# A change to a kernel

A Trainium2 kernel in raw Bass. Each change is traced through the code before it is run; then its result is given, and at the end why.

## The inputs

From the reference program:

~~~python
kernel_name = 'mk_prb_d4_jaxref_r8_578ae8'
~~~

The reference program's inputs, by name, type and shape:

~~~text
L0_attn_x: float32 [8, 512, 128]
L0_attn_Wq: float32 [128, 128]
L0_attn_bq: float32 [128]
L0_attn_Wk: float32 [128, 128]
L0_attn_bk: float32 [128]
L0_attn_Wv: float32 [128, 128]
L0_attn_bv: float32 [128]
L0_attn_temperature: float32 [16, 1, 1]
L0_ffn_w_gate: int32 [384, 128]
L0_ffn_w_up: int32 [384, 128]
L0_ffn_w_down: int32 [128, 384]
L1_attn_Wq: float32 [128, 128]
L1_attn_bq: float32 [128]
L1_attn_Wk: float32 [128, 128]
L1_attn_bk: float32 [128]
L1_attn_Wv: float32 [128, 128]
L1_attn_bv: float32 [128]
L1_attn_Wo: float32 [128, 128]
L1_attn_bo: float32 [128]
L1_ffn_r1_w: float32 [64, 134]
L1_ffn_r1_b: float32 [64]
L1_ffn_r2_w: float32 [32, 64]
L1_ffn_w_up: float32 [32, 512, 128]
L1_ffn_w_down: float32 [32, 128, 256]
L1_ffn_a_up: float32 [16, 256, 128]
L1_ffn_a_down: float32 [16, 128, 128]
L2_attn_Wq: float32 [128, 128]
L2_attn_Wk: float32 [128, 128]
L2_attn_Wv: float32 [128, 128]
L2_attn_Wm1: float32 [32, 128]
L2_attn_bm1: float32 [32]
L2_attn_Wm2: float32 [16, 32]
L2_attn_bm2: float32 [16]
L2_attn_Wproj: float32 [128, 128]
L2_attn_Wfc: float32 [512, 128]
L2_attn_Wcp: float32 [128, 512]
L2_ffn_w_g: float32 [8, 128]
L2_ffn_c_fc: float32 [8, 128, 512]
L2_ffn_c_proj: float32 [8, 512, 128]
L3_attn_Wq: float32 [128, 128]
L3_attn_Wk: float32 [128, 128]
L3_attn_Wv: float32 [128, 128]
L3_attn_Wb: float32 [128, 4]
L3_attn_conv_q_w: float32 [128, 4]
L3_attn_conv_k_w: float32 [128, 4]
L3_attn_conv_v_w: float32 [128, 4]
L3_attn_ms_w3: float32 [128, 3]
L3_attn_ms_w15: float32 [128, 15]
L3_attn_ms_w31: float32 [128, 31]
L3_attn_kernel_mix_w: float32 [96, 32]
L3_attn_channel_mixer_w: float32 [128, 128]
L3_attn_fusion_w1: float32 [140, 256]
L3_attn_fusion_b1: float32 [256]
L3_attn_fusion_w2: float32 [256, 12]
L3_attn_fusion_b2: float32 [12]
L3_attn_o_norm_w: float32 [32]
L3_attn_Wo: float32 [128, 128]
L3_ffn_v_first: float32 [4, 256, 128]
L3_ffn_capital_shares: float32 [3]
L3_ffn_ln1_w: float32 [128]
L3_ffn_ln1_b: float32 [128]
L3_ffn_ln2_w: float32 [128]
L3_ffn_ln2_b: float32 [128]
L3_ffn_Wr: float32 [128, 128]
L3_ffn_Wv: float32 [128, 128]
L3_ffn_Wo: float32 [128, 128]
L3_ffn_Ws: float32 [128, 128]
L3_ffn_K_rwkv: float32 [2, 128, 512]
L3_ffn_V_rwkv: float32 [2, 512, 128]
L3_ffn_conf_rwkv: float32 [2, 128]
L3_ffn_W1: float32 [128, 128]
L3_ffn_W2: float32 [128, 128]
L3_ffn_W3: float32 [128, 128]
L3_ffn_conf_trans: float32 [128]
L3_ffn_w_diff: float32 [128]
L3_ffn_W_aff: float32 [128, 3]
L3_ffn_W_bridge: float32 [128, 128]
~~~

## The kernel

This version passes the check below. Parts that the changes do not touch are left out, as marked.

~~~python
import itertools
from contextlib import ExitStack
import numpy as np
import concourse.bass as bass
from concourse import mybir
F32 = mybir.dt.float32
I32 = mybir.dt.int32
U32 = mybir.dt.uint32
BF16 = mybir.dt.bfloat16
F16 = mybir.dt.float16
ALU = mybir.AluOpType
ACT = mybir.ActivationFunctionType
# ... lines 13 to 15 left out
NTOK = NB * T
H0 = 16
HD = C // H0
EPS = 1e-5
class Core:
    def __init__(self, nc, ctx):
        self.nc, self.ctx, self.sems = nc, ctx, []
    def sb(self, name, shape, dt=F32):
        return self.ctx.enter_context(self.nc.sbuf_tensor(name, shape, dt))
    def ps(self, name, shape, dt=F32):
        return self.ctx.enter_context(self.nc.psum_tensor(name, shape, dt))
    def sem(self, name):
        self.sems.append(self.nc.alloc_semaphore(name))
# ... lines 29 to 35 stand in the diff
        m = v.bn_stats(g.stats[:, n].rearrange("p s k -> p (s k)"),
                       src[:, b, 2 * n - b * R:2 * n - b * R + 2].rearrange("p s c -> p c s"))
    return m
def layer_norm(nc, g, tag, src, dst, dst_T, scale=1.0, bias=None, by_row=False, ahead=None):
    ctx = ExitStack()
    with ctx:
        k = Core(nc, ctx)
        stats = g.stats
        var, std, rstd = (k.sb(f"ln{tag}_{n}", [128, NB * R // 2, 2]) for n in ("var", "std", "rstd"))
        ps = k.ps(f"ln{tag}_ps", [128, 3, T])
        var_ready, std_ready, rstd_ready, xn_ready, last_ready, turned, copied = (g.sem(f"ln{tag}_{n}") for n in (
            "var_ready", "std_ready", "rstd_ready", "xn_ready", "last_ready", "turned", "copied"))
        def normalise(eng, b, r):
# ... lines 49 to 55 stand in the diff
                    ahead(sp)
            @block.vector
            def _(v):
                v.tensor_scalar(var[:], stats[:, :, :, 2:3].rearrange("p n s o -> p n (s o)"),
                                1.0 / C, EPS, ALU.mult, ALU.add).then_inc(var_ready, 1)
                v.wait_ge(std_ready, 1)
                v.reciprocal(rstd[:], std[:]).then_inc(rstd_ready, 1)
                v.drain()
                for b in range(NB):
                    for r in range(R - 1):
                        m = normalise(v, b, r)
                    m.then_inc(xn_ready, 1)
            @block.gpsimd
# ... lines 69 to 125 left out
def attention0(nc, g, w, ahead):
    ctx = ExitStack()
    with ctx:
# ... lines 129 to 138 left out
        FIRST = 2
        NSP = 2 * 3 * 16
        temp_bk = k.sb("a0_temp_bk", [128, C])
        parts_next = k.sb("a0_parts_next", [128, 3, 2 * T], BF16)
        c1 = ExitStack()
        with c1:
            k1 = Core(nc, c1)
            KV = k1.sb("a0_KV", [128, 2, 2 * T])
            rest = k1.sb("a0_rest", [128, 2, 2 * T])
            parts = [k1.sb("a0_parts", [128, 3, 2 * T], BF16), parts_next]
            ps = [k1.ps(f"a0_proj{i}", [128, 3, T]) for i in range(2)]
            S = {n: g.sem(f"a0p_{n}") for n in (
# ... lines 151 to 157 stand in the diff
                    sp.wait_ge(S["parts_ready"], 1)
                    spill_left(sp, rows_k[0], parts[0][:, :, 0:T], spilled)
                    spill_right(sp, rows_v[0], parts[0][:, :, T:2 * T], spilled)
                    sp.wait_ge(spilled, NSP)
                    load(sp, 0, 0)
                @block.tensor
                def _(pe):
                    pe.wait_ge(g.a0_loaded, 7 * 16)
                    for b in range(FIRST):
                        s = b % 2
                        xr = g.XT[:, b].rearrange("c (r p) -> c r p", r=R)
                        for n, W in enumerate((Wk, Wv)):
# ... lines 170 to 173 left out
                def _(v):
# ... lines 175 to 195 left out
                    for b in range(FIRST):
                        second(b)
                        if b + 1 < FIRST:
# ... lines 199 to 201 left out
                def _(a):
# ... lines 203 to 206 left out
                    first(0)
                    for b in range(FIRST):
                        s = b % 2
                        a.wait_ge(S["projected"], b + 1)
                        a.activation(QT[:, b], ps[s][:, 2].rearrange("c (r p) -> c r p", r=R), ACT.Identity,
                                     bias=bq[:]).then_inc(S["q_read"], 1)
                        a.wait_ge(S["second_rest"], b + 1)
                        a.copy(parts[b][:, 1], rest[:, s]).then_inc(S["second_cast"], 1)
                        if b + 1 < FIRST:
                            first(b + 1)
                @block.gpsimd
                def _(pool):
# ... lines 219 to 224 stand in the diff
        QS = k.sb("a0_QS", [C, R, 4 * 128])
        E = k.sb("a0_E", [128, NE, 2, T])
        nmax, Z, rZ = (k.sb(f"a0_{n}", [128, 2, 2, 2, 2]) for n in ("nmax", "Z", "rZ"))
        ps_s = [k.ps(f"a0_scores{i}", [128, 2, T]) for i in range(3)]
        ps_turns = [k.ps(f"a0_turn{i}", [128, T]) for i in range(2)]
        KV, rest = k.sb("a0_KV_next", [128, 2 * T]), k.sb("a0_rest_next", [128, 2 * T])
        parts = parts_next
        S = {n: g.sem(f"a0_{n}") for n in (
            "scores_ready", "max_ready", "exp_ready", "scale_ready", "used", "added",
            "k_made", "k_read", "v_made", "kv_ready", "q_made", "q_read", "parts_ready", "spilled")}
        def unit(u):
            rd, n = divmod(u, 4)
            i, rr = divmod(rd, 2)
            r1, q = divmod(n, 2)
            return rd, i, 2 * rr + r1, r1, q
        def batches(body):
            for b in range(NB):
                body(b, b % 2, b > 0)
        def bank(b, u):
            return ps_s[(b * NU + u) % 3]
        def out_bank(b):
# ... lines 246 to 252 stand in the diff
                for b in range(1, NB):
                    n = b - FIRST + 1
                    if n > 0:
                        sp.wait_ge(S["parts_ready"], n)
                    spill_left(sp, rows_k[b], parts[:, :, 0:T], S["spilled"])
                    spill_right(sp, rows_v[b], parts[:, :, T:2 * T], S["spilled"])
                    sp.wait_ge(S["spilled"], b * NSP)
                    if n > 0:
                        sp.wait_ge(S["scores_ready"], (b - 1) * NU)
                    load(sp, b, b % 2)
            @block.gpsimd
            def _(pool):
                for b in range(FIRST, NB):
                    n = b - FIRST + 1
# ... lines 267 to 276 left out
                    pool.tensor_copy(parts[:, 2], rest[:]).then_inc(S["parts_ready"], 1)
            @block.vector
            def _(v):
# ... lines 280 to 299 left out
                def take_k(n):
                    ps_p = next_bank(n - 1)
                    v.wait_ge(S["k_made"], n)
                    if n > 1:
                        v.wait_ge(S["parts_ready"], n - 1)
# ... lines 305 to 315 left out
                def body(b, s, has_prev):
                    for u in range(NU):
# ... lines 318 to 324 left out
                        if u == 13 and b + FIRST < NB:
                            take_k(b + 1)
                        if u == 19 and b + FIRST < NB:
# ... lines 328 to 332 left out
            def _(a):
                def body(b, s, has_prev):
                    for u in range(NU):
                        rd, i, r, r1, q = unit(u)
                        if u == 25 and b + FIRST < NB:
                            a.wait_ge(S["q_made"], b + 1)
                            a.activation(QT[:, b + FIRST], next_bank(b)[:].rearrange("c (r p) -> c r p", r=R), ACT.Identity,
# ... lines 340 to 349 left out
            def _(pe):
# ... lines 351 to 376 left out
                def next_rows(b, u):
                    ps_p, x = next_bank(b), g.XT[:, b + FIRST]
# ... lines 379 to 400 left out
                def body(b, s, has_prev):
                    for u in range(NU):
                        scores(b, s, u, has_prev)
                        if u >= 8:
                            if u == 8 and has_prev:
                                if b - 1 + FIRST < NB:
# ... lines 407 to 412 left out
                        if b + FIRST < NB:
# ... lines 414 to 416 left out
                    for part in range(4):
                        outputs(NB - 1, 1, rd, part)
def ffn0(nc, g, w, ahead):
    NH = 3
    ctx = ExitStack()
    with ctx:
        k = Core(nc, ctx)
        wi = g.f0_weights
        wf = [k.sb(f"f0_wf{n}", [C, NH * 128]) for n in range(3)]
        sig = k.sb("f0_sig", [128, NH, T])
        Hd = k.sb("f0_H", [128, 2, NH, T])
        ps_g = k.ps("f0_g", [128, NH, T])
# ... lines 429 to 435 stand in the diff
            @block.vector
            def _(v):
                v.wait_ge(g.f0_loaded, 48)
                for n in range(3):
                    v.tensor_copy(wf[n][:], wi[n][:])
                v.drain()
                for n in range(3):
                    m = v.tensor_scalar(wf[n][:], wf[n][:], float(np.float32(1.0 / 127.0)), None, ALU.mult)
                m.then_inc(S["weights"], 1)
                def add(b):
                    v.wait_ge(S["out"], b + 1)
                    xb = g.X[:, b].rearrange("p r c -> p (r c)")
# ... lines 448 to 507 left out
    S = {n: g.sem(f"a1p_{n}") for n in ("projected", "evicted", "v_done", "v_read", "mixed", "rotated", "rested", "cast")}
# ... lines 509 to 610 left out
def attend1(nc, g, A, P, batches, move, ahead, Y, got, weight):
    SCALE = float(1.0 / np.sqrt(HD))
    KR = HD * TERMS
    max_rows, V1, nmax, maxT, max_rest, max_parts, OZ, rZ, rZw, S = (P[n] for n in (
        "max_rows", "V1", "nmax", "maxT", "max_rest", "max_parts", "OZ", "rZ", "rZw", "sems"))
# ... lines 616 to 621 left out
    with ctx:
# ... lines 623 to 644 left out
                if later(m, u)[0] < NMH:
                    next_slot("first", *later(m, u))
                if u == TURN:
                    next_slot("turn", m)
                if u == SPREAD and m:
                    next_slot("spread", m)
        next_slot("turn", NMH)
        next_slot("spread", NMH)
        next_slot("project", NMH)
        def slot_bank(n):
            return ps_f[n % 2]
        def unit(u):
# ... lines 657 to 663 stand in the diff
                    sp.wait_ge(S["max_split"], m + 1)
                    if m:
                        sp.wait_ge(S["max_moved"], m * 32)
                    sp.dma_start(max_rows.rearrange("n p s -> p n s"), max_parts[:]).then_inc(S["max_spilled"], 16)
                    sp.wait_ge(S["max_spilled"], m * 16 + 16)
                    for x in range(2):
                        sp.dma_start(Qh[64 * x + KR:64 * x + KR + 3, s, 4 * hf:4 * hf + 4],
                                     max_rows.rearrange("n (x p r) s -> x n p (r s)", x=2, r=R)[x]
                                     ).then_inc(S["max_moved"], 16)
                if opens:
                    max_to_rows(0, 0, 0)
                for b in batches:
# ... lines 676 to 998 left out
    v.drain()
    v.tensor_tensor(f, f, slot, ALU.add)
    v.drain()
    v.tensor_scalar(f, f, -1.0, None, ALU.add)
    v.drain()
    v.tensor_copy(idx_put, f)
    v.drain()
def turn_rows(nc, g, tag, src, dst, E, beside=None):
    ctx = ExitStack()
    with ctx:
        k = Core(nc, ctx)
        ps = [k.ps(f"{tag}_turned{i}", [E, T]) for i in range(3)]
# ... lines 1011 to 1017 stand in the diff
                    if b >= 3:
                        pe.wait_ge(read_v if b % 2 == 0 else read_a, (b - 3) // 2 + 1)
                    for r in range(R):
                        m = pe.transpose(ps[b % 3][:, r * 128:(r + 1) * 128], src[:, b, r], g.ident[:])
                    m.then_inc(turned, 1)
            @block.scalar
            def _(a):
                for b in range(0, NB, 2):
                    a.wait_ge(turned, b + 1)
                    out, in_ = spread(b)
                    a.copy(out, in_).then_inc(read_a, 1)
            @block.vector
# ... lines 1030 to 1038 left out
def route1(nc, g, w, tops, idx_put, idx_get, ahead, A, weights, weights_loaded, rows):
# ... lines 1040 to 1043 left out
    with ctx:
# ... lines 1045 to 1055 left out
        with c1:
            k1 = Core(nc, c1)
            r1a, r1b = k1.sb("f1_r1a", [C, 64]), k1.sb("f1_r1b", [6, 64])
            b1, r2 = k1.sb("f1_b1", [64, 1]), k1.sb("f1_r2", [64, NE])
            stats = k1.sb("f1_stats", [128, NT, 6])
            bst = k1.sb("f1_bst", [128, NT // 2, 2, 3])
            tmp = k1.sb("f1_tmp", [128, NT, C])
            stT = k1.sb("f1_stT", [6, 2, T])
            hT = k1.sb("f1_hT", [64, 2, T])
            ps_h = [k1.ps(f"f1_ps_h{i}", [64, T]) for i in range(2)]
            ps_t = [k1.ps(f"f1_ps_t{i}", [6, T]) for i in range(2)]
            ps_l = [k1.ps(f"f1_ps_l{i}", [128, R, NE]) for i in range(2)]
            S = {n: g.sem(f"f1_{n}") for n in ("loaded", "abs_ready", "sums", "roots", "stats_ready", "turned", "stT_ready",
# ... lines 1069 to 1075 stand in the diff
                        sp.dma_start(t[:], w[n]).then_inc(S["loaded"], 16)
                    ahead(sp)
                @block.vector
                def _(v):
                    def col(n, ts=slice(0, NT)):
                        return stats[:, ts, n:n + 1].rearrange("p t o -> p (t o)")
                    def moment(n):
                        return bst[:, :, :, n:n + 1].rearrange("p n s o -> p (n s o)")
                    for n in range(NT // 2):
                        v.bn_stats(bst[:, n].rearrange("p s k -> p (s k)"), xn[:, 2 * n:2 * n + 2].rearrange("p s c -> p c s"))
                    v.drain()
                    v.tensor_copy(col(0), moment(1))
                    v.tensor_tensor(q[:], moment(1), moment(1), ALU.mult)
# ... lines 1089 to 1160 left out
                        hidden(b)
                        if b:
                            logits(b - 1)
                    logits(NB - 1)
        SH = [128, NT, NE]
        J = projection1(nc, g, k, weights, weights_loaded, rows)
        product, evict, cast, mix, rotate, remain, add_v, spill, landed = (J[n] for n in (
            "product", "evict", "cast", "mix", "rotate", "remain", "add_v", "spill", "landed"))
        EARLY = 9
        c2 = ExitStack()
        with c2:
            k2 = Core(nc, c2)
# ... lines 1173 to 1179 stand in the diff
                    v.drain()
                    v.tensor_tensor(P[:], P[:], bc(q[:], SH), ALU.subtract).then_inc(sub, 1)
                    v.wait_ge(ex, 1)
                    v.tensor_reduce(sum4[:], P[:].rearrange("p t (n l) -> p t l n", l=4), AX.X, ALU.add)
                    v.drain()
                    v.tensor_reduce(sum2[:], sum4[:].rearrange("p t (m l) -> p t m l", l=2), AX.X, ALU.add)
                    v.drain()
                    v.tensor_reduce(q[:], sum2[:], AX.X, ALU.add)
                    v.drain()
                    v.reciprocal(tops[0][:], q[:])
                    v.wait_ge(weights_loaded, 4 * 16)
                    add_v(v, 0)
# ... lines 1192 to 1220 left out
        with c3:
# ... lines 1222 to 1231 left out
            turn_rows(nc, g, "f1_score", P[:].rearrange("p (b r) e -> p b r e", r=R), ST, NE, first_rotation)
            SQ, eqm = (k3.sb(f"f1_{n}", [128, LQ]) for n in ("SQ", "eqm"))
            pre, D = (room[:, 2 * n:2 * n + 2].rearrange("p b t -> p (b t)") for n in range(2))
            D_tok = room[:, 4:6].rearrange("p b t -> p (b t)").rearrange("p (b r e) -> p b r e", b=NB, r=R)
            fold, before = k3.sb("f1_fold", [128, 128]), k3.sb("f1_before", [128, 128])
            base = k3.sb("f1_base", [128, 1])
            fold_half, cnt_half = k3.sb("f1_fold_half", [128, 128], F16), k3.sb("f1_cnt_half", [128, 1], F16)
            cand = k3.sb("f1_cand", [128, 1], I32)
            cnt, need, off = (k3.sb(f"f1_{n}", [128, 1]) for n in ("cnt", "need", "off"))
            ps_c = k3.ps("f1_ps_c", [128, 4])
            ps_d = k3.ps("f1_ps_d", [128, 2, R, 128])
            small = ps_d[:, 0, 0].bitcast(I32)
# ... lines 1244 to 1250 stand in the diff
                        sp.dma_start(SQ[32 * p:32 * p + 32], ST[:, 2 * p:2 * p + 2].rearrange("e b t -> e (b t)")
                                     ).then_inc(S["spread"], 16)
                    for t, n in ((fold, "fold"), (before, "before"), (base, "L1_base")):
                        sp.dma_start(t[:], w[n]).then_inc(S["spread"], 16)
                    spill(sp, 0)
                    spill(sp, 1)
                    landed(sp, 0)
                    A["load"](sp, 0, 0, 0)
                    A["load"](sp, 0, 0, 1)
                    A["load_v"](sp, 0, 0)
                    spill(sp, 2)
                    landed(sp, 1)
# ... lines 1263 to 1397 left out
def experts1(nc, g, E, ye, stored):
    NE, CAP = 32, int(1.25 * NTOK / 32)
    HALF = CAP // 2
    NL = NL1
    ctx = ExitStack()
    with ctx:
        k = Core(nc, ctx)
        xe, rows_loaded = E["xe"], E["rows_loaded"]
        up, down, aup, adown = E["up"], E["down"], E["aup"], E["adown"]
        xT = k.sb("f1_xT", [C, 2, CAP])
        sg = k.sb("f1_sg", [128, 2, 3, CAP])
        hd = k.sb("f1_hd", [128, 2, 3, CAP])
        ps_x = k.ps("f1_ps_x", [C, 2, 512])
        ps_g = k.ps("f1_ps_g", [128, 2, 512])
# ... lines 1412 to 1418 stand in the diff
                for e in range(NL, NE):
                    sp.wait_ge(S["x_turned"], e - NL + 1)
                    sp.dma_start(xe[:, e % NL], rows[e]).then_inc(rows_loaded[e % NL], 16)
                    sp.wait_ge(S["gu_done"], e - NL + 1)
                    E["load_up"](sp, e)
                    sp.wait_ge(S["y_done"], e - NL + 1)
                    E["load_down"](sp, e)
                    if e % 2:
                        E["load_adapter"](sp, e // 2)
            @block.tensor
            def _(pe):
                def turn(e):
# ... lines 1431 to 1578 left out
def route2(nc, g, w, tops, idx_put, mix, consts, loaded, scatter_first):
# ... lines 1580 to 1584 left out
    with ctx:
# ... lines 1586 to 1589 left out
        eq, rest = k.sb("f2_eq", [128, NT, NE]), k.sb("f2_rest", [128, NT, NE])
        slot = k.sb("f2_slot", [128, 2, NT])
        q, gap = k.sb("f2_q", [128, NT]), k.sb("f2_gap", [128, NT])
        wg, rev, base, less = consts
        less16, same16, ones16 = (k.sb(f"f2_{n}", [128, 128], BF16) for n in ("less16", "same16", "ones16"))
        LT = k.sb("f2_LT", [128, QUADS, R, 128])
        hit16 = k.sb("f2_hit16", [128, NB, R, KE], BF16)
        sum16 = k.sb("f2_sum16", [128, NB, KE], BF16)
        valid, posn = k.sb("f2_valid", [128, NT, KE]), k.sb("f2_posn", [128, NT, KE])
        hid = k.sb("a2_hid", [32, 2, T])
        ps_h = [k.ps(f"a2_ps_h{i}", [32, T]) for i in range(2)]
        ps_x = [k.ps(f"a2_ps_x{i}", [C, T]) for i in range(4)]
        ps_p = k.ps("f2_ps_p", [128, NB, R, KE])
# ... lines 1603 to 1609 stand in the diff
                scatter_first(pool)
            @block.tensor
            def _(pe):
                def scores(s):
                    for j in range(4):
                        m = pe.matmul(ps_x[s][32 * j:32 * j + 32, :], wg[:], g.XT[:, 4 * s + j], start=True, stop=True)
                    m.then_inc(S["scores_done"], 1)
                def turn_scores(s):
                    pe.wait_ge(S["scores_read"], s + 1)
                    for r in range(R):
                        m = pe.transpose(ps_x[2 + s][:, r * 128:(r + 1) * 128], LT[:, s, r], g.ident[:])
                    m.then_inc(S["scores_turned"], 1)
# ... lines 1622 to 1746 left out
def experts_and_scan2(nc, g, w, mix, yT, first, bufs, weights_at, put, ahead, stored):
# ... lines 1748 to 1760 left out
    with ctx:
        k = Core(nc, ctx)
        selI, selJ, pick = mix["selI"], mix["selJ"], mix["pick"]
        xe = k.sb("f2_xe", [128, 2, 2, C + 1])
        row_at = k.sb("f2_row_at", [128, 4, 2], U32)
        xT = k.sb("f2_xT", [C, 2, TS])
        hr = k.sb("f2_hr", [128, 2, NF, TS])
        gk_e, kv = k.sb("a2m_gk_e", [128, 3, T]), k.sb("a2m_kv", [128, 2, T])
        NS = NT + 1
        state = k.sb("a2m_state", [128, NS, T])
        ps_k, ps_v, ps_d, ps_q = (k.ps(f"a2m_ps_{n}", [128, T]) for n in "kvdq")
        ps_x, ps_y = k.ps("f2_ps_x", [128, T]), k.ps("f2_ps_y", [128, T])
        ps_h = k.ps("f2_ps_h", [128, NF, TS])
        S = {n: g.sem(f"f2m_{n}") for n in ("x_turned", "xT_ready", "h_done", "r_ready", "h_ready", "y_done", "y_ready",
                                            "gated", "k_spread", "v_spread", "expanded", "k_read", "kv_done", "scanned",
# ... lines 1776 to 1782 stand in the diff
                    if t < TILES:
                        if t >= 2:
                            sp.wait_ge(S["x_turned"], t - 1)
                            sp.wait_ge(S["row_ready"], t - 1)
                        sp.dma_start(xe[:, t % 2].rearrange("p h c -> p (h c)"), in_rows[t]).then_inc(xl[t % 2], 16)
                def load_weights(t):
                    e = t // TE + 2
                    if t % TE == TE - 1 and e < NE:
                        sp.wait_ge(S["y_done"], t + 1)
                        sp.dma_start(up[:, e % 2], w["L2_ffn_c_fc"][e]).then_inc(wl[e % 2], 16)
                        sp.dma_start(down[:, e % 2], w["L2_proj"][e]).then_inc(wl[e % 2], 16)
                sp.wait_ge(put, 16 * 2 * NB * R)
# ... lines 1795 to 1974 left out
def scan2(nc, g, mix, yT, batches, beside, ahead):
# ... lines 1976 to 1978 left out
    START = batches.start
    tag = f"a2_{START}"
    ctx = ExitStack()
    with ctx:
        k = Core(nc, ctx)
        selI, selJ, pick = mix["selI"], mix["selJ"], mix["pick"]
        gk_e, kv = k.sb(f"{tag}_gk_e", [128, 3, T]), k.sb(f"{tag}_kv", [128, 2, T])
        state = k.sb(f"{tag}_state", [128, NT, T])
        ps_k = k.ps(f"{tag}_ps_k", [128, T])
        ps_v = [k.ps(f"{tag}_ps_v{i}", [128, T]) for i in range(2)]
        ps_d = [k.ps(f"{tag}_ps_d{i}", [128, T]) for i in range(2)]
        ps_q = [k.ps(f"{tag}_ps_q{i}", [128, T]) for i in range(2)]
# ... lines 1991 to 1997 stand in the diff
            @block.tensor
            def _(pe):
                def spread(ps, name, sel, i, turn):
                    b, t = START + i // NT, ORDER[i % NT]
                    rows = slice(32 * ((t // 2 + turn) % 4), 32 * ((t // 2 + turn) % 4) + 32)
                    return pe.matmul(ps[:], sel[rows, t % 2], mix[name][rows, b], start=True, stop=True)
                def spread_k(i):
                    if i >= ALL:
                        return
                    if i:
                        pe.wait_ge(S["k_read"], i)
                    spread(ps_k, "gk", selI, i, 3).then_inc(S["k_spread"], 1)
# ... lines 2010 to 2093 left out
def finish2(nc, g, weights, weights_loaded, yT, Y, got, stored, weight):
    NF = 4
    RMS_EPS = float(np.finfo(np.float32).eps)
    ctx = ExitStack()
    with ctx:
        k = Core(nc, ctx)
        Wp, Wfc, Wcp = weights
        ypT = k.sb("a2_ypT", [C, 2, T])
        sq = k.sb("a2_sq", [128, 2, R, C])
        ms, inv = k.sb("a2_ms", [128, 2, R]), k.sb("a2_inv", [128, 2, R])
        hr = k.sb("a2_hr", [128, 2, NF, T])
        ps_y = [k.ps(f"a2_ps_y{i}", [128, T]) for i in range(2)]
        ps_p = k.ps("a2_ps_p", [128, T])
        ps_f = [k.ps(f"a2_ps_f{i}", [128, T]) for i in range(3)]
# ... lines 2108 to 2114 stand in the diff
                    sp.wait_ge(s, 20 * 32)
                rows = g.outs2.rearrange("(n b p r) c -> n b p (r c)", n=2, b=NB, r=R)
                for b in range(NB):
                    for n in range(2):
                        sp.dma_start(Y[:, n, b * R:(b + 1) * R].rearrange("p r c -> p (r c)"), rows[n, b]
                                     ).then_inc(got[b], 16)
            @block.tensor
            def _(pe):
                def project(b):
                    if b >= 2:
                        pe.wait_ge(S["y_added"], b - 1)
                        pe.wait_ge(S["sq_ready"], b - 1)
                    for r in range(R):
# ... lines 2128 to 2296 left out
def ffn3(nc, g, w, out_rows):
# ... lines 2298 to 2300 left out
    with ctx:
# ... lines 2302 to 2310 left out
        with c1:
            k1 = Core(nc, c1)
            rows = k1.sb("f3_rows", [128, NB, R, C])
            km = Core(nc, ExitStack())
            W = km.sb("f3_W", [C, 5, C])
            def load_weights(sp):
                sp.wait_ge(g.ln_cols_loaded, 16)
                sp.dma_start(W[:], w["L3_mix"]).then_inc(mix_loaded, 16)
                for t, src in zip(weights, (w["L3_bidw"], w["L3_ffn_capital_shares"].unsqueeze(0).broadcast_to([128, 3]),
                                            w["rev32"][:, 29:32], w["L3_W13"], w["L3_K"], w["L3_V"])):
                    sp.dma_start(t[:], src).then_inc(weights_loaded, 16)
            layer_norm(nc, g, "3a", g.XN, rows, HT, scale=ln_cols[:, 0:1], bias=ln_cols[:, 1:2], by_row=True,
                       ahead=load_weights)
            Ws2 = km.sb("f3_Ws2", [C, C])
            rg, pr = km.sb("f3_rg", [C, 2, T]), km.sb("f3_pr", [C, 2, T])
# ... lines 2326 to 2332 stand in the diff
                        x, i = HT[:, b], b % 2
                        if b >= 2:
                            pe.wait_ge(S["p_ready"], b - 1)
                            pe.wait_ge(S["sg_ready"], b - 1)
                        pe.matmul(ps_r[i][:], W[:, 0], x, start=True, stop=True).then_inc(S["r_done"], 1)
                        pe.matmul(ps_v[i][:], W[:, 1], x, start=True, stop=True).then_inc(S["v_done"], 1)
                        pe.matmul(ps_s[i][:], Ws2[:], x, start=True, stop=True).then_inc(S["s_done"], 1)
                    def outputs(b):
                        pe.wait_ge(S["p_ready"], b + 1)
                        if b >= 2:
                            pe.wait_ge(S["o_read"], b - 1)
                        for r in range(R):
# ... lines 2345 to 2392 left out
def experts3(nc, g, weights, weights_loaded, SG, HT, out_rows):
# ... lines 2394 to 2396 left out
    with ctx:
        k = Core(nc, ctx)
        bidw, cap, rev, W, K, V = weights
        conf = k.sb("f3_conf", [128, R, 4])
        bid = k.sb("f3_bid", [128, R, 3])
        wt = k.sb("f3_wt", [128, 2, R, 3])
        top = k.sb("f3_top", [128, R])
        hr = k.sb("f3_hr", [128, 2, NH, T])
        yT = k.sb("f3_yT", [C, 2, T])
        ps_b = k.ps("f3_ps_b", [128, R, 7])
        ps_h = [k.ps(f"f3_ps_h{i}", [128, T]) for i in range(3)]
        ps_y = [k.ps(f"f3_ps_y{i}", [C, T]) for i in range(2)]
        ps_t = [k.ps(f"f3_ps_t{i}", [128, T]) for i in range(2)]
# ... lines 2410 to 2416 stand in the diff
                for b in range(NB):
                    sp.wait_ge(S["added"], 3 * b + 3)
                    sp.dma_start(out_rows[:, b], g.X[:, b].rearrange("p r c -> p (r c)")).then_inc(stored, 16)
                sp.wait_ge(stored, NB * 16)
            @block.tensor
            def _(pe):
                def bids(b):
                    if b:
                        pe.wait_ge(S["bids_read"], b)
                    for r in range(R):
                        m = pe.matmul(ps_b[:, r], HT[:, b, r * 128:(r + 1) * 128], bidw[:],
                                      start=True, stop=True)
# ... lines 2429 to 2607 left out
def chunk_inputs3(nc, g, consts, consts_loaded, VT, G, MK2, spill, mats):
    NC3 = T // 32
    ctx = ExitStack()
    with ctx:
# ... lines 2612 to 2617 left out
        beta, kb, vb = (k.sb(f"a3_{n}", [C, T]) for n in ("beta", "kb", "vb"))
        nrm, rs = k.sb("a3_nrm", [64, T]), k.sb("a3_rs", [64, T])
        ka, vk = k.sb("a3_ka", [C, 2, 2, T]), k.sb("a3_vk", [C, 2, 2, T])
        A = k.sb("a3_A", [128, 2, T])
        ps_p = [k.ps(f"a3_ps_p{i}", [C, T]) for i in range(3)]
        ps_b = k.ps("a3_ps_b", [C, T])
        ps_n = k.ps("a3_ps_n", [C, 2, T])
        ps_a, ps_l = k.ps("a3_ps_a", [128, T]), k.ps("a3_ps_l", [128, T])
        S = {n: g.sem(f"a3a_{n}") for n in (
            "mk_done", "mk_read", "we_ready", "proj_done", "beta_done", "beta_ready", "sig_ready", "y_ready", "sq_ready",
            "sums_done", "roots_ready", "rs_ready", "spread_done", "normed", "kb_ready", "hc_ready", "a_done", "l_done",
            "a_masked", "l_masked")}
# ... lines 2630 to 2636 stand in the diff
                    s = b % 2
                    sp.wait_ge(S["a_masked"], b + 1)
                    sp.wait_ge(S["l_masked"], b + 1)
                    sp.dma_start(spill["ka"][b], ka[:, s].rearrange("p a t -> p (a t)")).then_inc(spilled[s], 16)
                    for h in range(4):
                        sp.dma_start(mats[b, h].rearrange("n c e -> c n e"),
                                     A[32 * h:32 * h + 32, s].rearrange("c (n e) -> c n e", e=32)
                                     ).then_inc(spilled[s], 16)
                for b in range(NB):
                    s = b % 2
                    if b:
                        spill_chunks(b - 1)
# ... lines 2649 to 2816 left out
def recurrence3(nc, g, w, VT, G, taps, MS, MK2, OT, spill, mats, invs):
# ... lines 2818 to 2822 left out
    with ctx:
# ... lines 2824 to 2840 left out
        with c1:
# ... lines 2842 to 2847 left out
            S = {n: g.sem(f"a3c_{n}") for n in ("mats_loaded", "inverted", "solved", "eye_loaded", "u_done", "u_read", "w_done",
                                                "w_read", "o_read", "tapped", "ms_done", "ms_read", "mix_done", "mix_read")}
            stored = [g.sem(f"a3c_stored{t}") for t in range(NG)]
            q_loaded = [g.sem(f"a3c_q_loaded{b}") for b in range(NB)]
            inv_loaded = [g.sem(f"a3c_inv_loaded{i}") for i in range(RING3)]
            loaded = [g.sem(f"a3c_loaded{i}") for i in range(RING3)]
            conv = [(b, s) for b in range(NB) for s in range(MIXED3)]
            AHEAD, PER = 78, 3
            conv_of = [conv[AHEAD + PER * i:AHEAD + PER * (i + 1)] for i in range(NHB)]
            late = [(s, b) for j in range(0, NB, 2) for s in range(MIXED3 + 1, MS3) for b in (j, j + 1)]
            LEAD = 24
            late_of = [late[LEAD + 6 * i:LEAD + 6 * (i + 1)] for i in range(NHB)]
# ... lines 2860 to 2866 stand in the diff
                        s = b % RING3
                        sp.wait_ge(stored[b // 2], 16)
                        for h in range(4):
                            sp.dma_start(invT[32 * h:32 * h + 32, s], invs[b, h].rearrange("n e c -> e n c")
                                         ).then_inc(inv_loaded[s], 16)
                    def load_q(b):
                        sp.dma_start(AQ[:, b, 1].rearrange("p n c -> p (n c)"), spill["q"][b]).then_inc(q_loaded[b], 16)
                    for t in range(NG):
                        sp.dma_start(M[:, t].rearrange("p c e -> p (c e)"),
                                     mats.rearrange("(t b) h n c e -> t (b h n) (c e)", b=2)[t]).then_inc(S["mats_loaded"], 16)
                    sp.dma_start(eye[:], w["L3_eye32"]).then_inc(S["eye_loaded"], 16)
                    for b in range(RING3):
# ... lines 2879 to 3010 left out
                        v.tensor_tensor(AQ[:, b, 1, ns], AQ[:, b, 1, ns], ps_w[p][:, :, 32:64], ALU.subtract
                                        ).then_inc(S["w_read"], 1)
                        if i - 1 in mixed:
                            c = mixed[i - 1]
                            v.wait_ge(S["mix_done"], c + 1)
                            v.wait_ge(S["ms_read"], c + 1)
                            v.tensor_tensor(MS[:, c], MS[:, c], ps_c[:], ALU.add).then_inc(S["mix_read"], 1)
                        if p:
                            pair_statistics(v, g, g.XN, b)
        ps_s = [k.ps(f"a3_ps_s{i}", [128, 2, 8, 64]) for i in range(2)]
        ps_c = [k.ps(f"a3_ps_d{i}", [C, T]) for i in range(2)]
        S = {n: g.sem(f"a3s_{n}") for n in ("out_read", "conv_done")}
# ... lines 3023 to 3029 stand in the diff
                    pe.wait_ge(state_ready[f], n)
                    if f == 0 and n >= 3:
                        pe.wait_ge(S["out_read"], n - 2)
                    for b in range(4 * f, 4 * f + 4):
                        for h in range(4):
                            hs = slice(32 * h, 32 * h + 32)
                            m = pe.matmul(ps_s[n % 2][hs, f, b % 4], St[hs, n % 2, b], AQ[hs, b, :, n], start=True, stop=True)
                    m.then_inc(moved[f], 1)
                for n in range(1, NC3):
                    move(n, 0)
                    move(n, 1)
                    if n in LATE:
# ... lines 3042 to 3069 left out
def fusion3(nc, g, w, VT, MS, OT):
    NH = 4 * R
    ctx = ExitStack()
    with ctx:
# ... lines 3074 to 3089 left out
        ps_h = k.ps("a3f_ps_h", [128, 2, T])
        ps_l = k.ps("a3f_ps_l", [128, NH, 3])
        ps_o, ps_y = k.ps("a3f_ps_o", [C, T]), k.ps("a3f_ps_y", [128, T])
        S = {n: g.sem(f"a3d_{n}") for n in (
            "loaded", "wo_ready", "turned", "br_ready", "F_ready", "F_turned", "FT_ready", "h_done", "h_ready", "l_done",
            "l_read", "diff_ready", "exp_ready", "o_ready", "sq_ready", "ss_ready", "root_ready", "on_ready", "o_turned", "oT_ready",
            "y_done", "y_read")}
        NLD = 7 * 16
        def heads(x):
            return x.rearrange("p (m d) -> p m d", d=32)
        def by_row(x):
            return x.rearrange("c (p r) -> c r p", r=R)
        def in_time(x):
# ... lines 3103 to 3109 stand in the diff
                               (b2, w["L3_attn_fusion_b2"].unsqueeze(0).broadcast_to([128, 12])), (nw, w["L3_nw"]),
                               (Wo, w["L3_attn_Wo"])):
                    sp.dma_start(t[:], src).then_inc(S["loaded"], 16)
            @block.tensor
            def _(pe):
                def turn(b, n):
                    i = 3 * b + n
                    if i >= 2:
                        pe.wait_ge(S["br_ready"], i - 1)
                    x = (MS[:, b], OT[:, b], VT[:, b, PAD3:PAD3 + T])[n]
                    for r in range(R):
                        m = pe.transpose(ps_t[i % 2][:, r * 128:(r + 1) * 128], by_row(x)[:, r], g.ident[:])
                    m.then_inc(S["turned"], 1)
# ... lines 3123 to 3319 left out
def build(nc, w, out):
    ctx = ExitStack()
    with ctx:
# ... lines 3323 to 3337 left out
        until_l2 = ctx.enter_context(ExitStack())
        first = Core(nc, until_l2)
        g.a0_weights = [first.sb(f"a0_w{n}", [C, C]) for n in "qkv"] + [
            first.sb("a0_bkv", [128, 2, C]), first.sb("a0_bq", [C, 1]), first.sb("a0_temp", [128, 1])]
        g.a0_loaded = nc.alloc_semaphore("a0_loaded")
        g.f0_weights = [first.sb(f"f0_wi{n}", [C, 3 * 128], I32) for n in range(3)]
        g.f0_loaded = nc.alloc_semaphore("f0_loaded")
        g.ln_cols_loaded = nc.alloc_semaphore("ln_cols_loaded")
        until_l1 = ctx.enter_context(ExitStack())
        fills = Core(nc, until_l1)
        zeros = fills.sb("zeros", [128, 1280])
        empty = fills.sb("empty", [128, 10, C + 1])
# ... lines 3350 to 3356 stand in the diff
                v.memset(empty[:, :, 0:C], 0.0)
                v.memset(empty[:, :, C:C + 1], NO_TOKEN)
                for b in range(NB):
                    v.wait_ge(x_loaded[b // 2], 16)
                    pair_statistics(v, g, g.X, b)
            @block.sync
            def _(sp):
                for i in range(4):
                    bs = slice(2 * i, 2 * i + 2)
                    sp.dma_start(g.X[:, bs].rearrange("p b r c -> p b (r c)"),
                                 w["L0_attn_x"][bs].rearrange(x_rows, r=R)).then_inc(x_loaded[i], 16)
                sp.dma_start(g.ident[:], w["identity"]).then_inc(loaded, 16)
# ... lines 3369 to 3518 left out
~~~

## The check

Each version is built for the chip and then run in the instruction-level simulator with its race detector on. The run must end, and the outputs must be finite and agree with the reference within bounds. A version can fail by a data race, a semaphore race, a deadlock, NaN or inf, wrong values, a read of memory that it has not written, or a refusal by the build. The simulator fills memory that was never written with NaN and refuses most reads of bytes that still belong to an earlier tile.

## Change 1, to the kernel above

~~~diff
--- before.py
+++ after.py
@@ -29,7 +29,7 @@
         return self.sems[-1]
     def recycle_sems(self):
         self.nc.clear_and_free_semaphores(self.sems)
-        self.nc.all_engine_barrier()
+        self.nc.all_engine_barrier(sem_only=True)
         self.sems = []
 def pair_statistics(v, g, src, b):
     for n in range(b * R // 2, (b + 1) * R // 2):
@@ -49,7 +49,7 @@
             n, s = divmod(b * R + r, 2)
             return eng.tensor_scalar(dst[:, b, r], src[:, b, r], stats[:, n, s, 1:2], rstd[:, n, s:s + 1],
                                      ALU.subtract, ALU.mult)
-        with nc.Block() as block:
+        with nc.Block(no_gpsimd_drain=True) as block:
             if ahead is not None:
                 @block.sync
                 def _(sp):
@@ -151,7 +151,7 @@
                 "projected", "kv_read", "q_read", "kv_ready", "first_cast", "second_rest", "second_cast", "third_rest",
                 "parts_ready")}
             spilled = g.sem("a0p_spilled")
-            with nc.Block() as block:
+            with nc.Block(no_gpsimd_drain=True) as block:
                 @block.sync
                 def _(sp):
                     ahead(sp)
@@ -219,6 +219,7 @@
                     for b in range(FIRST):
                         pool.wait_ge(S["third_rest"], b + 1)
                         pool.tensor_copy(parts[b][:, 2], rest[:, b % 2]).then_inc(S["parts_ready"], 1)
+                    pool.wait_ge(S["parts_ready"], FIRST)
         NU = H0 * R // 2
         NRD = NU // 4
         NE = 16
@@ -246,7 +247,7 @@
             return ps_turns[b % 2]
         def next_bank(b):
             return ps_turns[(b + 1) % 2]
-        with nc.Block() as block:
+        with nc.Block(no_gpsimd_drain=True) as block:
             @block.sync
             def _(sp):
                 sp.wait_ge(rows_sem[0], 64)
@@ -429,7 +430,7 @@
         ps_u = k.ps("f0_u", [128, NH, T])
         ps_o = [k.ps(f"f0_o{i}", [128, T]) for i in range(2)]
         S = {n: g.sem(f"f0_{n}") for n in ("weights", "gu", "sig", "h", "out", "added")}
-        with nc.Block() as block:
+        with nc.Block(no_gpsimd_drain=True) as block:
             @block.sync
             def _(sp):
                 ahead(sp)
@@ -657,7 +658,7 @@
             i, r2 = divmod(u, 8)
             r, q = divmod(r2, 2)
             return i, r, q
-        with nc.Block() as block:
+        with nc.Block(no_gpsimd_drain=True) as block:
             @block.sync
             def _(sp):
                 def max_to_rows(m, s, hf):
@@ -1011,7 +1012,7 @@
         turned, read_a, read_v = (g.sem(f"{tag}_{n}") for n in ("turned", "read_a", "read_v"))
         def spread(b):
             return (dst[:, b].rearrange("e (p r) -> e p r", r=R), ps[b % 3][:].rearrange("e (r p) -> e p r", r=R))
-        with nc.Block() as block:
+        with nc.Block(no_gpsimd_drain=True) as block:
             @block.tensor
             def _(pe):
                 for b in range(NB):
@@ -1069,7 +1070,7 @@
                                                "h_done", "h_ready", "logits", "logits_read")}
             NG = 4
             GT = NT // NG
-            with nc.Block() as block:
+            with nc.Block(no_gpsimd_drain=True) as block:
                 @block.sync
                 def _(sp):
                     for t, n in ((r1a, "L1_r1a"), (r1b, "L1_r1b"), (b1, "L1_b1"), (r2, "L1_r2"), (rev, "rev32")):
@@ -1173,7 +1174,7 @@
             eq, rest = k2.sb("f1_eq", SH), k2.sb("f1_rest", SH)
             sum4, sum2 = k2.sb("f1_sum4", [128, NT, 4]), k2.sb("f1_sum2", [128, NT, 2])
             sub, ex = g.sem("f1_sub"), g.sem("f1_ex")
-            with nc.Block() as block:
+            with nc.Block(no_gpsimd_drain=True) as block:
                 @block.vector
                 def _(v):
                     v.tensor_reduce(q[:], P[:], AX.X, ALU.max)
@@ -1244,7 +1245,7 @@
             bits, clear = small[:, 0:31], small[:, 32:33]
             S = {n: g.sem(f"f1_{n}") for n in ("spread", "count_ready", "folded", "tail_ready", "tail_folded", "D_ready",
                                                "D_turned")}
-            with nc.Block() as block:
+            with nc.Block(no_gpsimd_drain=True) as block:
                 @block.sync
                 def _(sp):
                     for p in range(NQ):
@@ -1412,7 +1413,7 @@
         ps_u = k.ps("f1_ps_u", [128, 2, 512])
         ps_y = k.ps("f1_ps_y", [128, 2, 512])
         S = {n: g.sem(f"f1e_{n}") for n in ("x_turned", "xT_ready", "gu_done", "sg_ready", "h_ready", "y_done", "y_ready")}
-        with nc.Block() as block:
+        with nc.Block(no_gpsimd_drain=True) as block:
             @block.sync
             def _(sp):
                 rows = g.slots1.rearrange("(e p two) c -> e p two c", p=HALF, two=2)
@@ -1603,7 +1604,7 @@
         S = {n: g.sem(f"f2_{n}") for n in ("scores_done", "scores_read", "scores_turned", "logits_ready",
                                            "hits_ready", "counted", "put_ready", "gap_ready", "exp_ready", "nbm2_ready",
                                            "hid_done", "hid_ready", "made", "taken")}
-        with nc.Block() as block:
+        with nc.Block(no_gpsimd_drain=True) as block:
             @block.gpsimd
             def _(pool):
                 pool.wait_ge(S["put_ready"], 1)
@@ -1776,7 +1777,7 @@
                                             "state_ready", "picked", "sum_read", "q_spread", "row_ready")}
         xl = [g.sem(f"f2m_x_loaded{i}") for i in range(2)]
         in_rows = g.slots2.rearrange("(n p two) c -> n p (two c)", p=128, two=2)
-        with nc.Block() as block:
+        with nc.Block(no_gpsimd_drain=True) as block:
             @block.sync
             def _(sp):
                 def load(t):
@@ -1991,7 +1992,7 @@
         ps_y = k.ps(f"{tag}_ps_y", [128, T])
         S = {n: g.sem(f"{tag}_{n}") for n in ("k_spread", "v_spread", "expanded", "k_read", "kv_done", "scanned", "state_ready", "picked",
                                            "y_read")}
-        with nc.Block() as block:
+        with nc.Block(no_gpsimd_drain=True) as block:
             @block.sync
             def _(sp):
                 ahead(sp)
@@ -2108,7 +2109,7 @@
         ps_m = [k.ps(f"a2_ps_m{i}", [128, T]) for i in range(2)]
         S = {n: g.sem(f"a2m_{n}") for n in ("y_done", "p_done", "p_read", "sq_ready", "y_added", "f_done",
                                             "f_read", "h_ready", "m_steps", "m_done", "m_added")}
-        with nc.Block() as block:
+        with nc.Block(no_gpsimd_drain=True) as block:
             @block.sync
             def _(sp):
                 for s in stored:
@@ -2326,7 +2327,7 @@
             ps_r, ps_v, ps_s, ps_o = ([km.ps(f"f3_ps_{n}{i}", [128, T]) for i in range(2)] for n in "rvso")
             S = {n: g.sem(f"f3_{n}") for n in ("w_done", "w_ready", "r_done", "v_done", "s_done", "r_ready",
                                                "sg_ready", "p_ready", "o_done", "o_read")}
-            with nc.Block() as block:
+            with nc.Block(no_gpsimd_drain=True) as block:
                 @block.tensor
                 def _(pe):
                     def inputs(b):
@@ -2410,7 +2411,7 @@
         S = {n: g.sem(f"f3e_{n}") for n in ("bids_done", "conf_ready", "bids_read", "h_done", "g_ready", "relu_ready", "h_ready",
                                             "y_done", "yT_ready", "turned", "added")}
         stored = g.sem("f3e_stored")
-        with nc.Block() as block:
+        with nc.Block(no_gpsimd_drain=True) as block:
             @block.sync
             def _(sp):
                 sp.wait_ge(g.slots_zeroed, 16 * 20)
@@ -2630,7 +2631,7 @@
         spilled = [g.sem(f"a3a_spilled{i}") for i in range(2)]
         NSP = 7 * 16
         NLD = 9 * 16
-        with nc.Block() as block:
+        with nc.Block(no_gpsimd_drain=True) as block:
             @block.sync
             def _(sp):
                 def spill_chunks(b):
@@ -2860,7 +2861,7 @@
             mixed = {5 * j + 2 + n: 2 * j + n for j in range(NB // 2 - 1) for n in range(2)}
             def conv_bank(b):
                 return ps_m[(b + 1) % 2 if b < 6 else 0]
-            with nc.Block() as block:
+            with nc.Block(no_gpsimd_drain=True) as block:
                 @block.sync
                 def _(sp):
                     def load_inverses(b):
@@ -3023,7 +3024,7 @@
         moved = [g.sem(f"a3s_moved{i}") for i in range(2)]
         state_ready = [g.sem(f"a3s_state_ready{i}") for i in range(2)]
         LATE = {4: NB - 2, 6: NB - 1}
-        with nc.Block() as block:
+        with nc.Block(no_gpsimd_drain=True) as block:
             @block.tensor
             def _(pe):
                 def move(n, f):
@@ -3103,7 +3104,7 @@
             return x.rearrange("c (r p) -> c p r", r=R)
         def turns(i):
             return [b if 0 <= b < NB else None for b in (i + 2, i + 1, i, i - 1, i - 2, i - 3)]
-        with nc.Block() as block:
+        with nc.Block(no_gpsimd_drain=True) as block:
             @block.sync
             def _(sp):
                 for t, src in ((W1x, w["L3_W1x"]), (W1f, w["L3_W1f"]), (b1, w["L3_b1"]), (W2, w["L3_W2"]),
@@ -3350,7 +3351,7 @@
         loaded = g.sem("loaded")
         x_loaded = [g.sem(f"x_loaded{i}") for i in range(4)]
         x_rows = "b (p r) c -> p b (r c)"
-        with nc.Block() as block:
+        with nc.Block(no_gpsimd_drain=True) as block:
             @block.vector
             def _(v):
                 v.memset(zeros[:], 0.0).then_inc(zeroed, 1)
~~~

### Trace

1. The hunks in order.
   - `recycle_sems`: the barrier after `clear_and_free_semaphores(self.sems)` becomes `all_engine_barrier(sem_only=True)`. The clear before it touches every semaphore in the list.
   - Block headers, twenty in all, become `nc.Block(no_gpsimd_drain=True)`: `layer_norm`, both blocks of `attention0`, `ffn0`, `attend1`, `turn_rows`, three in `route1`, `experts1`, `route2`, `experts_and_scan2`, `scan2`, `finish2`, `ffn3`, `experts3`, `chunk_inputs3`, two in `recurrence3`, `fusion3`, `build`. No tile, bank, shape or index moves.
   - First block of `attention0`: `pool.wait_ge(S["parts_ready"], FIRST)` is added after the pool loop.

2. What the flag can remove. By its name it takes away the drain of GpSimd at the block's end. The drains of the other engines and the joining of the engines are not named by it. The Trainium skill's GPSIMD page says that completion gates only what waits on an instruction's semaphore, and that consecutive Pool instructions are no barrier between the eight cores. So after the change a Pool instruction that nobody waits for may still run when the next block begins. Each block with Pool work therefore needs a waiter for the last Pool increment, or an explicit drain, for the data.

3. First block of `attention0`, Pool work. `FIRST = 2`. Trip b=0: wait `third_rest` 1, copy `rest[:, 0]` into `parts[0][:, 2]`, `parts_ready` goes to 1. Trip b=1: wait `third_rest` 2, copy `rest[:, 1]` into `parts[1][:, 2]`, which is `parts_next`, `parts_ready` goes to 2. The printed sync code waits only `sp.wait_ge(S["parts_ready"], 1)`, so it covers b=0 and not b=1.

4. Who reads b=1's result? The second block's sync code runs `for b in range(1, NB)` with `n = b - FIRST + 1`. At b=1, n=0, so no `parts_ready` wait happens, and `spill_left(sp, rows_k[1], parts[:, :, 0:T], ...)` reads `parts_next` at once. With the drain gone this would race with the Pool copy. The same copy reads `rest`, which belongs to `k1` and is freed at the end of `c1`; `KV_next`, `rest_next`, `QS` or `E` may take its bytes. The added wait holds Pool's stream until `parts_ready` is 2, that is, until both copies have landed on all cores, before Pool joins the block's end. Both hazards close on that line.

5. Can the new wait hang? The only printed increments of `S["parts_ready"]` in that block are the two Pool copies, so the value 2 is reached without any further engine. `S` is rebound to the `a0_` dictionary only after the `with` block, so the name still means `a0p_parts_ready`. Pool waits on a semaphore that Pool itself raises by completed instructions; the wait comes after both in the stream. No cycle arises. As a race question, a single producer raises it, so no other increment can meet the wait.

6. Second block of `attention0`. The batches are 8: `x_loaded` has four entries, each for two batches. Pool runs b=2..7 and ends each trip with `tensor_copy(parts[:, 2], rest[:]).then_inc(S["parts_ready"], 1)`. At b=2 the count is 1, at b=4 it is 3, at b=7 it is 6. Sync waits n: at b=2 it waits 1, at b=4 it waits 3, at b=7 it waits 6, then waits `spilled` at 7 × `NSP`. The last Pool increment is met by sync inside the block, so the copy's read of `rest` and its write are ordered before the block's end through sync.

7. `layer_norm`. Vector takes `range(R - 1)` rows and raises `xn_ready`; the Pool body is in lines left out, with a semaphore `last_ready` that fits the remaining row. Does anyone wait for its last value? The waiters are left out, so it cannot be read here. The names `last_ready` and `turned` point to TensorE waiting for each batch before it transposes, but that stays unread.

8. Blocks where Pool issues DMAs. `route2` has `pool.wait_ge(S["put_ready"], 1)` and then `scatter_first(pool)`. These are SWDGE DMAs; the DMA page gives the full completion semaphore as the ordering for landed bytes. The next reader begins with `sp.wait_ge(put, 16 * 2 * NB * R)`, a whole count over all scatters. The later `sp.wait_ge(s, 20 * 32)` in `finish2` and `sp.wait_ge(g.slots_zeroed, 16 * 20)` in `experts3` follow the same form. Descriptors read `idx_put` and the rows; with `put` full, those reads are over as well.
   The lifetime of the scattered source between issue and that wait sits in lines left out.

9. Blocks with no Pool body printed: `turn_rows` (tensor, scalar, vector shown), the move block of `recurrence3` and others. Where Pool has no work there, the flag can expose nothing of that block. Work that an earlier block left on Pool would already have met its own end by the cases above.

10. `recycle_sems`. The clear is issued, then the barrier. What does the weaker barrier have to order? Next use of a freed number must come after the clear. A barrier made of semaphores alone still makes each engine's sequencer pass after the others arrive, and the clear comes before it. For the clear, engine work still in flight could matter if it raised a cleared semaphore. The preceding block ends still drain TensorE, ScalarE, VectorE and SP; of the engine work, DMAs apart, Pool's late increments are the ones left, and each printed one is met by a waiter (steps 3 to 6). The PSUM page warns that a sequencer instruction does not wait for completion, so if the clear were an engine instruction the barrier could pass it; how the builder issues the clear is not printed, and the call sites are left out.

11. `build`'s first block. Vector runs `memset(zeros[:], 0.0).then_inc(zeroed, 1)`, so the fills go out by DMA counted in `g.slots_zeroed`, with a later wait. Pool's part of the block, if any, is left out. `empty` is written by vector, which is still drained.

12. Weighing. The one printed place where Pool's last result was guarded by the drain alone is b=1 of the first `attention0` block, and the added wait covers precisely that place. The riskiest new access is the spill of `parts_next` at b=1; `pool.wait_ge(S["parts_ready"], FIRST)` closes it. What remains is an unseen Pool increment without a waiter, which would show as a data or semaphore race. No printed line shows one, so the forecast is a pass.

Verdict before the run: it passes the check (chance of passing: 77 in 100).

### Result

The version passed the check. It also gave the right result on a Trainium2 chip.

## Why change 1 passed

A near version failed with a data race:

~~~text
RaceCondition: Single-core race (core 0)
READ(a0_parts_next) without proper synchronization with prior op WRITE(a0_parts_next) which is Pool instruction #15, but this READ is only synchronized with Pool instructions through #14. The current op is SDMA packets on HWDGE queue of SP (qSPDynamicHW) engines 0,1,2,3,4,5,6,7,8,9,10,11,12,13,14,15 (#40 on engine 0).
Prior Instruction I-377 :  PL TensorCopy wait:S[a0p_third_rest]>=2 out=[dt.bfloat16@a0_parts_next_set+2048:[[3072, 128], [1, 1024]]] in=[dt.float32@a0_rest_set+1024:[[2048, 128], [1, 1024]]]  update:S[a0p_parts_ready]++1
[cut]
~~~

From that version to this one:

~~~diff
--- before.py
+++ after.py
@@ -30,5 +30,5 @@
     def recycle_sems(self):
         self.nc.clear_and_free_semaphores(self.sems)
-        self.nc.all_engine_barrier()
+        self.nc.all_engine_barrier(sem_only=True)
         self.sems = []
 def pair_statistics(v, g, src, b):
@@ -220,4 +220,5 @@
                         pool.wait_ge(S["third_rest"], b + 1)
                         pool.tensor_copy(parts[b][:, 2], rest[:, b % 2]).then_inc(S["parts_ready"], 1)
+                    pool.wait_ge(S["parts_ready"], FIRST)
         NU = H0 * R // 2
         NRD = NU // 4
~~~

The change sets `no_gpsimd_drain=True` on the blocks, so Pool's last work in a block is ordered by what waits for its semaphore. The tightest place is the first block of `attention0`. Its sync code waits only for `S["parts_ready"]` to reach 1, but Pool's trip b=1 writes `parts_next` and raises it to 2. In the next block sync starts at b=1 with `n = 0`, skips its wait and spills `parts`, which is `parts_next`.

The line `pool.wait_ge(S["parts_ready"], FIRST)` keeps this right: Pool reaches the block's end only when both copies are complete. The deciding rule is in the Trainium skill's GPSIMD page: completion gates whatever waits on the semaphore, not later Pool instructions.

The near version lacks that wait. Its message names I-377, the copy from `a0_rest` that waits for `a0p_third_rest` at 2, as the unordered write; the read is ordered only through Pool #14. The reader is an SP DMA, likely the b=1 spill. In the original kernel the block-end GpSimd drain protected this read. The near version also kept the full barrier in `recycle_sems`, and that did not save it.

The trace in hindsight. The forecast was right. Steps 3 and 4 decided it: they found that the sync wait of 1 leaves b=1 uncovered, that `n=0` skips the next wait, and that the added line closes the gap. The near version's message confirms that path.

One count in step 1 is false: "twenty in all" block headers; its own list adds up to 21.

Steps 7, 8, 9 and 11 rested in part on left-out lines. Steps 2 and 10 guessed at what the builder's flag and barrier do. The pass settles those doubts for the simulator's check, and the right result on the chip shows that this version ran correctly there. Reuse of the freed `rest` bytes without the wait, raised in step 4, was not run to a message of its own.

To carry over. When the GpSimd drain at a block's end is dropped, check that the last Pool increment in that block has a waiter before the next block reads its output, especially where the next block skips its wait on the first trip.
